# Start-up and set-up schedule of the DLRM tower kernel: operand and count of the idle tensor-engine products, split of the pair set-up, timing of the register loads

A Trainium2 kernel in raw Bass, reviewed for correctness before it was run.

## The reference

~~~python
import numpy as np
import jax
import jax.numpy as jnp
def _softmax(x, axis=-1):
    return jax.nn.softmax(x, axis=axis)
def _gelu(x):
    return jax.nn.gelu(x, approximate=True)
def _silu(x):
    return jax.nn.silu(x)
def _sigmoid(x):
    return jax.nn.sigmoid(x)
def _layernorm(x, axis=-1, eps=1e-05):
    m = jnp.mean(x, axis=axis, keepdims=True)
    v = jnp.var(x, axis=axis, keepdims=True)
    return (x - m) / jnp.sqrt(v + eps)
def _scatter_add(tgt, idx, src, axis=0):
    return tgt.at[idx].add(src)
def _segment_sum(src, seg, n):
    return jax.ops.segment_sum(src, seg, n)
kernel_name = 'mk_dlrm_tower_d1_rec_r8_a2825f'
def setup_inputs(seed: int=0):
    np.random.seed(seed)
    _w = jnp.asarray
    def _rec_inputs():
        import jax
        import jax.numpy as jnp
        _tk = jax.random.key(seed)
        dense_ctx = jax.random.normal(jax.random.fold_in(_tk, 190), (512, 16), jnp.float32)
        ids = jnp.stack([jax.random.randint(jax.random.fold_in(_tk, 200 + f), (512,), 0, v, jnp.int32) for f, v in enumerate([1250, 1250, 1250, 1250, 1000, 12500, 1250, 1000])], axis=1)
        tbl_0 = 0.05 * jax.random.normal(jax.random.fold_in(_tk, 500 + 0), (1250, 1024), jnp.float32)
        tbl_1 = 0.05 * jax.random.normal(jax.random.fold_in(_tk, 500 + 1), (1250, 1024), jnp.float32)
        tbl_2 = 0.05 * jax.random.normal(jax.random.fold_in(_tk, 500 + 2), (1250, 1024), jnp.float32)
        tbl_3 = 0.05 * jax.random.normal(jax.random.fold_in(_tk, 500 + 3), (1250, 1024), jnp.float32)
        tbl_4 = 0.05 * jax.random.normal(jax.random.fold_in(_tk, 500 + 4), (1000, 1024), jnp.float32)
        tbl_5 = 0.05 * jax.random.normal(jax.random.fold_in(_tk, 500 + 5), (12500, 1024), jnp.float32)
        tbl_6 = 0.05 * jax.random.normal(jax.random.fold_in(_tk, 500 + 6), (1250, 1024), jnp.float32)
        tbl_7 = 0.05 * jax.random.normal(jax.random.fold_in(_tk, 500 + 7), (1000, 1024), jnp.float32)
        _rk = jax.random.fold_in(_tk, 7)
        W_top1 = 0.0310087 * jax.random.normal(jax.random.fold_in(_tk, 801), (1040, 512), jnp.float32)
        W_top2 = 0.0441942 * jax.random.normal(jax.random.fold_in(_tk, 802), (512, 256), jnp.float32)
        W_top3 = 0.0625 * jax.random.normal(jax.random.fold_in(_tk, 803), (256, 1), jnp.float32)
        b_top1 = jnp.zeros((512,), jnp.float32)
        b_top2 = jnp.zeros((256,), jnp.float32)
        return (dense_ctx, ids, tbl_0, tbl_1, tbl_2, tbl_3, tbl_4, tbl_5, tbl_6, tbl_7, W_top1, b_top1, W_top2, b_top2, W_top3)
    dense_ctx, ids, tbl_0, tbl_1, tbl_2, tbl_3, tbl_4, tbl_5, tbl_6, tbl_7, W_top1, b_top1, W_top2, b_top2, W_top3 = _rec_inputs()
    def _L0_rec_setup():
        import jax, jax.numpy as jnp
        import numpy as np
        B, F, H = (1024, 8, 1024)
        def _linear_params(key, fan_in, fan_out):
            kw, kb = jax.random.split(key)
            w = jax.random.normal(kw, (fan_in, fan_out), dtype=jnp.float32) * 0.02
            b = jax.random.normal(kb, (fan_out,), dtype=jnp.float32) * 0.02
            return (w, b)
        key = jax.random.key(seed)
        ks = jax.random.split(key, 7)
        field_vectors = jax.random.normal(ks[0], (B, F, H), dtype=jnp.float32)
        Wn1, bn1 = _linear_params(ks[1], H, H)
        Wn2, bn2 = _linear_params(ks[2], H, H)
        Wa1, ba1 = _linear_params(ks[3], 2 * H, H)
        Wa2, ba2 = _linear_params(ks[4], H, H)
        Wo1, bo1 = _linear_params(ks[5], 2 * H, H)
        Wo2, bo2 = _linear_params(ks[6], H, H)
        not_idx = jnp.array([2, 3], dtype=jnp.int64)
        and_pairs = jnp.array([[0, 1], [2, 3]], dtype=jnp.int64)
        or_pairs = jnp.array([[4, 5]], dtype=jnp.int64)
        return {'field_vectors': field_vectors, 'Wn1': Wn1, 'bn1': bn1, 'Wn2': Wn2, 'bn2': bn2, 'Wa1': Wa1, 'ba1': ba1, 'Wa2': Wa2, 'ba2': ba2, 'Wo1': Wo1, 'bo1': bo1, 'Wo2': Wo2, 'bo2': bo2, 'not_idx': not_idx, 'and_pairs': and_pairs, 'or_pairs': or_pairs}
    _L0_rec_all = _L0_rec_setup()
    _L0_rec_in = {k: v for k, v in _L0_rec_all.items() if k in ('Wn1', 'bn1', 'Wn2', 'bn2', 'Wa1', 'ba1', 'Wa2', 'ba2', 'Wo1', 'bo1', 'Wo2', 'bo2', 'not_idx', 'and_pairs', 'or_pairs')}
    del _L0_rec_all
    return {'dense_ctx': dense_ctx, 'ids': ids, 'tbl_0': tbl_0, 'tbl_1': tbl_1, 'tbl_2': tbl_2, 'tbl_3': tbl_3, 'tbl_4': tbl_4, 'tbl_5': tbl_5, 'tbl_6': tbl_6, 'tbl_7': tbl_7, 'W_top1': W_top1, 'b_top1': b_top1, 'W_top2': W_top2, 'b_top2': b_top2, 'W_top3': W_top3, 'L0_rec_Wn1': _L0_rec_in['Wn1'], 'L0_rec_bn1': _L0_rec_in['bn1'], 'L0_rec_Wn2': _L0_rec_in['Wn2'], 'L0_rec_bn2': _L0_rec_in['bn2'], 'L0_rec_Wa1': _L0_rec_in['Wa1'], 'L0_rec_ba1': _L0_rec_in['ba1'], 'L0_rec_Wa2': _L0_rec_in['Wa2'], 'L0_rec_ba2': _L0_rec_in['ba2'], 'L0_rec_Wo1': _L0_rec_in['Wo1'], 'L0_rec_bo1': _L0_rec_in['bo1'], 'L0_rec_Wo2': _L0_rec_in['Wo2'], 'L0_rec_bo2': _L0_rec_in['bo2'], 'L0_rec_not_idx': _L0_rec_in['not_idx'], 'L0_rec_and_pairs': _L0_rec_in['and_pairs'], 'L0_rec_or_pairs': _L0_rec_in['or_pairs']}
def reference(dense_ctx, ids, tbl_0, tbl_1, tbl_2, tbl_3, tbl_4, tbl_5, tbl_6, tbl_7, W_top1, b_top1, W_top2, b_top2, W_top3, L0_rec_Wn1, L0_rec_bn1, L0_rec_Wn2, L0_rec_bn2, L0_rec_Wa1, L0_rec_ba1, L0_rec_Wa2, L0_rec_ba2, L0_rec_Wo1, L0_rec_bo1, L0_rec_Wo2, L0_rec_bo2, L0_rec_not_idx, L0_rec_and_pairs, L0_rec_or_pairs):
    import jax
    import jax.numpy as jnp
    def _L0_rec_ref(field_vectors, Wn1, bn1, Wn2, bn2, Wa1, ba1, Wa2, ba2, Wo1, bo1, Wo2, bo2, not_idx, and_pairs, or_pairs):
        import jax, jax.numpy as jnp
        import numpy as np
        B, F, H = (1024, 8, 1024)
        def _linear_params(key, fan_in, fan_out):
            kw, kb = jax.random.split(key)
            w = jax.random.normal(kw, (fan_in, fan_out), dtype=jnp.float32) * 0.02
            b = jax.random.normal(kb, (fan_out,), dtype=jnp.float32) * 0.02
            return (w, b)
        num_fields = field_vectors.shape[1]
        x_not = jnp.take(field_vectors, not_idx, axis=1)
        t = jnp.tanh(jax.nn.relu(x_not @ Wn1 + bn1) @ Wn2 + bn2)
        iv = field_vectors.at[:, not_idx, :].set(t)
        def pair_fuse(pairs, W1, b1, W2, b2):
            v = jnp.concatenate([jnp.take(iv, pairs[:, 0], axis=1), jnp.take(iv, pairs[:, 1], axis=1)], axis=-1)
            return jax.nn.relu(v @ W1 + b1) @ W2 + b2
        and_out = pair_fuse(and_pairs, Wa1, ba1, Wa2, ba2)
        or_out = pair_fuse(or_pairs, Wo1, bo1, Wo2, bo2)
        processed = jnp.zeros((num_fields,), dtype=field_vectors.dtype).at[and_pairs.reshape(-1)].set(1.0).at[or_pairs.reshape(-1)].set(1.0)
        remaining = 1.0 - processed
        sum_res = and_out.sum(axis=1) + or_out.sum(axis=1) + jnp.einsum('bfh,f->bh', iv, remaining)
        count = and_pairs.shape[0] + or_pairs.shape[0] + remaining.sum()
        return sum_res / count
    e = jnp.stack([tbl_0[ids[:, 0]], tbl_1[ids[:, 1]], tbl_2[ids[:, 2]], tbl_3[ids[:, 3]], tbl_4[ids[:, 4]], tbl_5[ids[:, 5]], tbl_6[ids[:, 6]], tbl_7[ids[:, 7]]], axis=1)
    z = _L0_rec_ref(e, L0_rec_Wn1, L0_rec_bn1, L0_rec_Wn2, L0_rec_bn2, L0_rec_Wa1, L0_rec_ba1, L0_rec_Wa2, L0_rec_ba2, L0_rec_Wo1, L0_rec_bo1, L0_rec_Wo2, L0_rec_bo2, L0_rec_not_idx, L0_rec_and_pairs, L0_rec_or_pairs)
    z = z.reshape(z.shape[0], -1)
    h = jnp.concatenate([z, dense_ctx], axis=1)
    h = jnp.maximum(h @ W_top1 + b_top1, 0.0)
    h = jnp.maximum(h @ W_top2 + b_top2, 0.0)
    y = h @ W_top3
    return y
_drawn_inputs = setup_inputs
def setup_inputs(seed=0):
    import zlib
    import numpy as np
    out = dict(_drawn_inputs(seed))
    spreads = {'b_top1': (0.0, 0.1), 'b_top2': (0.0, 0.1)}
    factors = {'tbl_0': 4.332,
     'tbl_1': 4.528,
     'tbl_2': 8.0,
     'tbl_3': 8.0,
     'tbl_4': 4.766,
     'tbl_5': 4.729,
     'L0_rec_Wn1': 8.0,
     'L0_rec_bn1': 8.0,
     'L0_rec_Wn2': 8.0,
     'L0_rec_bn2': 8.0,
     'L0_rec_Wa1': 2.948,
     'L0_rec_ba1': 3.815,
     'L0_rec_Wo1': 3.554,
     'L0_rec_bo1': 7.943,
     'L0_rec_Wo2': 2.855}
    for name, (base, spread) in spreads.items():
        noise = np.random.default_rng([zlib.crc32(name.encode()), seed]).standard_normal(out[name].shape)
        drawn = base * np.exp(spread * noise) if base else spread * noise
        out[name] = jnp.asarray(drawn.astype(out[name].dtype))
    for name, factor in factors.items():
        out[name] = (out[name] * factor).astype(out[name].dtype)
    return out
~~~

## The kernel before

This version passed the check below.

Parts that the change does not touch are left out, as marked.

~~~python
from contextlib import ExitStack
import concourse.bass as bass
from concourse import mybir
FP32 = mybir.dt.float32
FP32R = mybir.dt.float32r
INT32 = mybir.dt.int32
ALU = mybir.AluOpType
ACT = mybir.ActivationFunctionType
AX = mybir.AxisListType
P = 128
B = 512
F = 8
H = 1024
KT = H // P
Q = 4
QC = H // Q
GROUPS = B // 32
BT = B // P
D1, D2, DENSE = 512, 256, 16
DG = 32
TOP1_PIECES = D1 // P
SLOTS = 8
PAIR_SLOTS = SLOTS - 2
SLOT_BUF = [0, 1, 4, 5, 6, 7, 6, 7]
T0_BUF, T1_BUF = 0, 1
ROW_BUF, SETUP_BUF = 2, 7
V_BUF, Z_BUF, TOP_BUF, LAST_BUF = 4, 5, 6, 7
BN1, BN2, BA1, BO1, BA2, BO2, BT1, BT2, W3 = 0, 8, 16, 24, 32, 40, 48, 52, 54
COLS = 56
C_ROW4, C_ROW, C_FIELD, C_BUF = 0, 8, 16, 24
CONSTS = 32
I_TILE, I_PICK, I_GROUP = 0, BT * F, BT * F + SLOTS
INTS = I_GROUP + GROUPS * F
P1, P2, Q5, Q6, Q7, P4, Q3 = range(7)
ORDER = [(P1, P2, Q5, Q6, Q7, P4, Q3), (P1, P2, Q5, Q3, Q6, Q7, P4), (P1, P2, Q5, Q6, Q7, P4, Q3)]
BANK_A, BANK_B = 4, 0
IDLE_PRODUCTS = 18
def bank_of(m):
    return (m + 4) % 8
STAGE_ENTRY = [0, 7, 14]
STAGE_HALVES = [1, 1, 2]
OZ, Z, TOP = 28, 32, 40
ENTRIES = 42
QUARTERS_OF = [4] * OZ + [8] * (Z - OZ) + [4] * (ENTRIES - Z)
Z_PARTS = [(6, 0, 0), (6, 1, 0), (7, 0, 0), (7, 1, 0), (7, 1, 1), (7, 0, 1), (6, 1, 1), (6, 0, 1)]
KEPT_X = (Z + 4, Z + 5)
def x_slot(e):
    return 4 * (e % 2) if e < Z + 4 else 4 * ((e + 1) % 2)
FIRST = [sum(QUARTERS_OF[:e]) for e in range(ENTRIES + 1)]
QUARTERS = FIRST[ENTRIES]
PIECES = QUARTERS // 2 + 1
DENSE_K = 8 * KT + TOP1_PIECES
# ... lines 53 to 68 left out
LOADED = {P1: (0, 0), P2: (1, 0), Q7: (0, 1), Q3: (1, 1)}
ADDED = {Q5: (0, 1), Q6: (1, 1), Q7: (1, 1), P4: (1, 0)}
R_SLOT = 4
R_PIECES = [2 * e + h for s in range(3) for j in ORDER[s] if j in (P2, Q7, Q3) for half in range(STAGE_HALVES[s])
# ... lines 73 to 82 left out
RAW_LOADED, W_SUMMED = {}, {}
# ... lines 84 to 96 left out
KEPT = [{P1: "C11", P2: "C22", Q6: "C12", Q7: "C22"}, {P1: "C11", Q5: "C22", Q6: "C12"},
        {P1: "C11", Q6: "C12", Q7: "C22"}]
COMBINED = [{P2: ("C11", 9, 10), Q7: ("C22", 2, 3), Q3: ("C12", 1, 1)},
# ... lines 100 to 111 left out
            for m in range(4):
                if j in COMBINED[s] and FIRST[e] + m + COMBINED[s][j][1 + step] == t:
                    found.append((s, j, m))
    return found
SUMS_AT = {
    (0, S1, 0): (4, 5), (0, S2, 0): (7, 8), (0, S3, 0): (11, 12), (0, S4, 0): (14, 15),
    (1, S1, 0): (28, 29), (1, S3, 0): (30, 31), (1, S2, 0): (32, 33), (1, S4, 0): (34, 36),
    (2, S1, 0): (65, 67), (2, S1, 1): (68, 71), (2, S3, 0): (72, 74), (2, S2, 0): (75, 76),
    (2, S3, 1): (76, 77), (2, S2, 1): (79, 80), (2, S4, 0): (81, 82), (2, S4, 1): (83, 84),
}
SUMS = sorted((t, key, i) for key, at in SUMS_AT.items() for i, t in enumerate(at))
SUM_COUNT = {(*key, i): n + 1 for n, (t, key, i) in enumerate(SUMS)}
SPLIT_AT = {1: (2, 3), 2: (2, 3), 13: (2, 3), TOP: (0, 1)}
TURNS_AT = {1: (3, 4), 2: (13, 15, 17, 19), 3: (22, 23, 25, 27), 4: (35, 37, 39, 41),
            5: (55, 56, 59, 60), 6: (95, 99, 103, 107), 7: (111, 112, 117, 119)}
def sum_done(s, which, half, kk):
    return max(SUM_COUNT[s, which, half, i] for i in range(2)) if s == 0 else SUM_COUNT[s, which, half, kk]
def dlrm_tower(nc, table, ints, weights, cols, consts, identity, dense_t, w_dense, out, zero_row):
    table_quarters = table.rearrange("v (q c) -> (v q) c", q=Q)
    with ExitStack() as ctx:
        def sb(name, shape, dt):
            return ctx.enter_context(nc.sbuf_tensor(name, shape, dt))
        def sem(name):
            return ctx.enter_context(nc.semaphore(name))
        XR = sb("XR", [P, 8, KT, B], FP32)
        XO = sb("XO", [P, 8, 2, B], FP32R)
        WO = sb("WO", [P, 2, 2, 1024], FP32R)
        WR = sb("WR", [P, 7, 1024], FP32)
        ident = sb("ident", [P, P], FP32R)
        col = sb("col", [P, COLS], FP32)
        rows0 = sb("rows0", [P, 2, BT], INT32)
        rows = sb("rows", [P, SLOTS - 1, GROUPS], INT32)
        rows_rest = sb("rows_rest", [P, BT, F], INT32)
        tab = sb("tab", [P, 8], INT32)
        inv = sb("inv", [P, 1], FP32)
        wti = sb("wti", [P, 2], FP32)
        final_bias = sb("final_bias", [P, KT], FP32)
        PS = ctx.enter_context(nc.psum_tensor("PS", [P, KT, B], FP32))
        XO_f = XO[:, :, :, :].rearrange("p k s b -> p k s b")
        WO_t = WO[:, :, :, :].rearrange("p r s (m k c) -> p r s m k c", m=2, k=4)
        def flat(buf):
            return XR[:, buf, :, :].rearrange("p k b -> p (k b)")
        setup_f = flat(SETUP_BUF)
        at = [0]
        def scratch(n):
            at[0] += n
            return setup_f[:, at[0] - n:at[0]]
        int_in = scratch(INTS).bitcast(INT32)
        cst = scratch(CONSTS)
        ident_in = scratch(P)
        row4 = scratch(GROUPS * F)
        row_t = scratch(BT * F)
        prod_t = scratch(2 * BT * F)
        rows_f = scratch((SLOTS - 1) * GROUPS)
        rows0_f = scratch(2 * BT)
        hot = scratch(SLOTS * F)
        in_pair, rest, is_not, wx, tmp8 = (scratch(F) for _ in range(5))
        both = scratch(2 * PAIR_SLOTS * F)
# ... lines 170 to 173 left out
        wt = scratch(2)
        same = scratch(1)
        cnt = scratch(1)
        prods = scratch((SLOTS - 1) * GROUPS * F)
        def rest_tile(b):
            k = 2 * (b % 2)
            return XR[:, V_BUF + b // 2, k:k + 2, :].rearrange("p k b -> p (k b)")
        Lf = flat(LAST_BUF)
        dense_raw = Lf[0:3 * DG, 0:B + D1]
        dense_x, dense_w = XO[0:3 * DG, KT - 1, 0, :], XO[0:3 * DG, KT - 1, 1, :]
        h2 = [Lf[:, 2 * B + B * k:3 * B + B * k] for k in range(D2 // P)]
        y_sb = Lf[0:1, 4 * B:5 * B]
        ints_in, consts_in, ident_in_done, cols_in, dense_in, out_done = (
            sem(n) for n in ("ints_in", "consts_in", "ident_in", "cols_in", "dense_in", "out_done"))
        chain = sem("chain")
        rows0_ready, rows1_ready, rows2_ready, ident_ready, setup_done = (
            sem(n) for n in ("rows0_ready", "rows1_ready", "rows2_ready", "ident_ready", "setup_done"))
        x0_in = [sem(f"x0_in{b}") for b in range(BT)]
        x0_turned, x0_raw = sem("x0_turned"), sem("x0_raw")
        x1_in = [sem(f"x1_in{b}") for b in range(2)]
        x1_turned, x1_raw = sem("x1_turned"), sem("x1_raw")
        raw_in = [sem(f"raw_in{r}") for r in range(7)]
        w_sum = [sem(f"w_sum{r}") for r in range(7)]
        w_hi, w_lo = sem("w_hi"), sem("w_lo")
        x_hi, x_lo = sem("x_hi"), sem("x_lo")
        quarter = sem("quarter")
        field_in = {(s, h): sem(f"field_in{s}_{h}") for s in range(2, SLOTS) for h in range(2)}
        field1_in = [sem(f"field1_in{i}") for i in range(2)]
        turned = sem("turned")
        t1_sum, t1_copy, sums = sem("t1_sum"), sem("t1_copy"), sem("sums")
        kept, dve_ev, pair_sums = sem("kept"), sem("dve_ev"), sem("pair_sums")
        c_out = {c: sem(f"{c}_out") for c in ("C11", "C12", "C21", "C22")}
        or_out, zr_ready, z_out = sem("or_out"), sem("zr_ready"), sem("z_out")
        rest_in = [sem(f"rest_in{b}") for b in range(BT)]
        z_part, rest_turned, rest_added = sem("z_part"), sem("rest_turned"), sem("rest_added")
        dense_zero, dense_hi, dense_lo = sem("dense_zero"), sem("dense_hi"), sem("dense_lo")
        top1_out, top_hi, top_lo = sem("top1_out"), sem("top_hi"), sem("top_lo")
        top2_done, h2_ready, y_done, y_ready = (sem(n) for n in ("top2_done", "h2_ready", "y_done", "y_ready"))
        def turned_count(slot, h):
            return 2 if slot == 1 else 4 * (slot - 2) + 2 * h + 4
# ... lines 214 to 221 left out
        def z_place(k):
            return (k + 4) % 8
        def source(e, kk, regs):
            k = 2 * kk
            if e < OZ:
                s, j, half = stage_of(e), product_of(e), half_of(e)
                if s == 2 and j in (P1, P2, P4):
                    slot = (2 if j in (P1, P2) else 4) + half
                    k0 = k + (4 if j == P1 else 0)
                    return XR[:, bass.ds(regs[slot], 1), k0:k0 + 2, :].rearrange("p o k b -> p (o k) b")
                buf, k0 = operand_place(s, j, half)
                return XR[:, buf, k0 + k:k0 + k + 2, :]
            if e < Z:
                slot, k0 = 6 + (e - OZ) // 2, 4 * (e % 2) + k
                return XR[:, bass.ds(regs[slot], 1), k0:k0 + 2, :].rearrange("p o k b -> p (o k) b")
            if e < TOP:
                matrix, kh, _ = Z_PARTS[e - Z]
# ... lines 239 to 252 left out
        BIAS = [BN1, BN2, BA1]
        FUNC = [ACT.Relu, ACT.Tanh, ACT.Relu]
# ... lines 255 to 257 left out
        def x0_bank(pair):
            return PS[:, pair, :].rearrange("p (k b) -> p k b", k=2)
        def pair_regs(eng, slots):
            return {s: eng.value_load(tab[0:1, s - 2:s - 1], min_val=0, max_val=7) for s in slots}
        def k_half(e, kh):
# ... lines 263 to 323 left out
        def _(pool):
            pool.wait_ge(rows0_ready, 1)
            for b in range(BT):
                pool.indirect_dma_start(flat(ROW_BUF)[:, H * b:H * (b + 1)], None, table,
# ... lines 328 to 357 left out
            def add_piece(s, j, h, half=0):
                e = entry_of(s, j, half)
                before = None if j == Q7 else entry_of(s, {Q5: P1, Q6: Q5, P4: Q6}[j], half)
                add_quadrant(2 * e + h, None if before is None else 2 * before + h)
            pool.wait_ge(rows1_ready, 1)
            for i in range(2):
                gather_quarter(i)
            for h in range(2):
                add_piece(0, Q6, h)
            pool.wait_ge(rows2_ready, 1)
            gather_half(2, 0)
            for h in range(2):
# ... lines 370 to 375 left out
            gather_half(3, 1)
            pool.wait_ge(setup_done, 1)
            gather_half(4, 0)
            for h in range(2):
# ... lines 380 to 420 left out
        def _(act):
# ... lines 422 to 472 left out
            def evacuate(t):
                e = max(i for i in range(ENTRIES) if FIRST[i] <= t)
                m = t - FIRST[e]
                if e < OZ:
# ... lines 477 to 479 left out
                    if j in KEPT[s]:
# ... lines 481 to 485 left out
                        bank = (BANK_B if j in (P2, Q5) else BANK_A) + m
                        nc.scalar.activation(place(s, KEPT[s][j], m), PS[:, bank, :], ACT.Copy).then_inc(kept, 1)
                    elif j == P4:
                        act.wait_ge(quarter, t + 1)
# ... lines 490 to 495 left out
                elif e == Z - 1:
                    act.wait_ge(quarter, t + 1)
                    if m == 0:
                        act.wait_ge(pair_sums, KT)
                    nc.scalar.activation(XR[:, 3, m, :], PS[:, bank_of(m), :], ACT.Relu,
                                         bias=col[:, BO1 + m:BO1 + m + 1])\
                        .then_inc(or_out, 1)
                elif e == TOP + 1:
                    act.wait_ge(quarter, t + 1)
                    nc.scalar.activation(XR[:, TOP_BUF, m, :], PS[:, bank_of(m), :], ACT.Relu,
                                         bias=col[:, BT1 + m:BT1 + m + 1])\
                        .then_inc(top1_out, 1)
                    act.wait_ge(top1_out, m + 1)
                    nc.scalar.activation(XO[:, 4 + m, 0, :], XR[:, TOP_BUF, m, :], ACT.Copy).then_inc(top_hi, 1)
            split_w(0)
            split_w(1)
            def x0_hi(h, pair):
                act.wait_ge(x0_turned, x0_done(h, pair))
                nc.scalar.activation(XO[:, 2 * pair:2 * pair + 2, 0, half_batch(h)], x0_bank(pair), ACT.Copy)\
                    .then_inc(x_hi, 1)
            def x0_keep(h, pair):
# ... lines 517 to 535 left out
            act.wait_ge(cols_in, 16)
            regs = {}
            for e in range(ENTRIES):
                n_q = QUARTERS_OF[e]
                split_at = SPLIT_AT.get(e, (1, 2))
                for m in range(n_q):
# ... lines 542 to 549 left out
                    for kk in range(2):
                        if m == split_at[kk] and 2 <= e + 1 < ENTRIES:
                            split_x(e + 1, kk)
                    if t == 2:
                        for pair in range(4):
                            act.wait_ge(x1_turned, x0_done(0, pair))
                            nc.scalar.activation(XR[:, 1, 2 * pair:2 * pair + 2, half_batch(0)], x0_bank(pair),
                                                 ACT.Copy).then_inc(x1_raw, 1)
                    if t:
                        evacuate(t - 1)
                    activate_later(t)
                    if t == 4:
                        for h in range(2):
                            act.wait_ge(t1_sum, h + 1)
                            nc.scalar.activation(WR[:, 2 + h, :], WR[:, h, :], ACT.Copy).then_inc(t1_copy, 1)
                    if t == 24:
                        act.wait_ge(setup_done, 1)
                        regs.update(pair_regs(act, range(2, SLOTS)))
            evacuate(QUARTERS - 1)
            for n in range(D2 // P):
                act.wait_ge(top2_done, n + 1)
                nc.scalar.activation(h2[n], PS[:, n, :], ACT.Relu, bias=col[:, BT2 + n:BT2 + n + 1])\
                    .then_inc(h2_ready, 1)
            act.wait_ge(y_done, 1)
            nc.scalar.activation(y_sb, PS[0:1, 2, :], ACT.Copy).then_inc(y_ready, 1)
        @block.vector
        def _(dve):
            links = [0]
            def link(ins):
                links[0] += 1
                ins.then_inc(chain, 1)
                dve.wait_ge(chain, links[0])
            V_ = nc.vector
            gf = "p (g f) -> p g f"
            sf = "p (s f) -> p s f"
            hot_sf = hot.rearrange(sf, f=F)
            row4_gf = row4.rearrange(gf, f=F)
            row_bf = row_t.rearrange(gf, f=F)
            dve.wait_ge(ints_in, 16)
            dve.wait_ge(consts_in, 16)
            V_.tensor_tensor(hot_sf, int_in[:, I_PICK:I_PICK + SLOTS].unsqueeze(2).broadcast_to([P, SLOTS, F]),
                             cst[:, C_FIELD:C_FIELD + F].unsqueeze(1).broadcast_to([P, SLOTS, F]), ALU.is_equal)
            link(V_.tensor_tensor(row_bf, int_in[:, I_TILE:I_TILE + BT * F].rearrange(gf, f=F),
                                  cst[:, C_ROW:C_ROW + F].unsqueeze(1).broadcast_to([P, BT, F]), ALU.add))
            for s in range(2):
                last = V_.tensor_tensor(prod_t[:, BT * F * s:BT * F * (s + 1)].rearrange(gf, f=F), row_bf,
                                        hot_sf[:, s, :].unsqueeze(1).broadcast_to([P, BT, F]), ALU.mult)
            link(last)
            link(V_.tensor_reduce(rows0_f, prod_t.rearrange(gf, f=F), AX.X, ALU.add))
            V_.tensor_copy(rows0[:, :, :].rearrange("p s b -> p (s b)"), rows0_f).then_inc(rows0_ready, 1)
            link(V_.scalar_tensor_tensor(out=row4_gf, in0=int_in[:, I_GROUP:I_GROUP + GROUPS * F].rearrange(gf, f=F),
                                         scalar=float(Q), in1=cst[:, C_ROW4:C_ROW4 + F].unsqueeze(1)
                                         .broadcast_to([P, GROUPS, F]), op0=ALU.mult, op1=ALU.add))
            def slot_rows(first, n):
# ... lines 604 to 610 left out
                return V_.tensor_copy(rows[:, first - 1:first - 1 + n, :].rearrange("p s g -> p (s g)"), rows_f[:, a:b])
            slot_rows(1, 1).then_inc(rows1_ready, 1)
            dve.wait_ge(ident_in_done, 16)
            V_.tensor_copy(ident[:, :], ident_in).then_inc(ident_ready, 1)
            def split_w(n):
                dve.wait_ge(w_hi, n + 1)
                V_.tensor_tensor(WO[:, n % 2, 1, :], WR[:, raw_slot(n), :], WO[:, n % 2, 0, :].bitcast(FP32),
                                 ALU.subtract).then_inc(w_lo, 1)
            def x0_lo(h, pair):
                dve.wait_ge(x_hi, x0_done(h, pair))
                k = slice(2 * pair, 2 * pair + 2)
                V_.tensor_tensor(XO[:, k, 1, half_batch(h)], x0_bank(pair),
                                 XO[:, k, 0, half_batch(h)].bitcast(FP32), ALU.subtract).then_inc(x_lo, 1)
            split_w(0)
            split_w(1)
            slot_rows(2, 6).then_inc(rows2_ready, 1)
            for h in range(2):
                x0_lo(h, 0)
                x0_lo(h, 1)
                if h:
                    for i in range(2):
                        dve.wait_ge(raw_in[2 + i], 16)
                        V_.tensor_tensor(WR[:, i, :], WR[:, i, :], WR[:, 2 + i, :], ALU.add).then_inc(t1_sum, 1)
                x0_lo(h, 2)
                x0_lo(h, 3)
            def setup_rest():
                V_.tensor_reduce(in_pair, hot[:, 2 * F:].rearrange("p (s f) -> p f s", f=F), AX.X, ALU.max)
                link(V_.tensor_tensor(is_not, hot[:, 0:F], hot[:, F:2 * F], ALU.max))
                V_.tensor_scalar(wx, is_not, -1.0, 1.0, ALU.mult, ALU.add)
                link(V_.tensor_scalar(rest, in_pair, -1.0, 1.0, ALU.mult, ALU.add))
                V_.tensor_reduce(cnt, rest, AX.X, ALU.add)
                link(V_.tensor_tensor(wx, wx, rest, ALU.mult))
                V_.scalar_tensor_tensor(out=prod_t[:, 0:BT * F].rearrange(gf, f=F), in0=row_bf, scalar=-float(zero_row),
                                        in1=wx.unsqueeze(1).broadcast_to([P, BT, F]), op0=ALU.add, op1=ALU.mult)
                link(V_.tensor_scalar(cnt, cnt, 1.0, float(PAIR_SLOTS // 2), ALU.mult, ALU.add))
                V_.tensor_scalar(rows_rest[:, :, :], prod_t[:, 0:BT * F].rearrange(gf, f=F), 1.0, float(zero_row), ALU.mult, ALU.add)
                V_.reciprocal(inv[:, :], cnt)
                for j in range(2):
                    V_.tensor_tensor(both[:, j * PAIR_SLOTS * F:(j + 1) * PAIR_SLOTS * F].rearrange(sf, f=F),
                                     hot_sf[:, 2:, :], hot_sf[:, j, :].unsqueeze(1).broadcast_to([P, PAIR_SLOTS, F]),
                                     ALU.mult)
                    V_.tensor_tensor(wt_prod[:, j * F:(j + 1) * F], hot_sf[:, j, :], rest, ALU.mult)
                V_.tensor_copy(buf_f, cst[:, C_BUF:C_BUF + PAIR_SLOTS])
                link(V_.tensor_tensor(tmp8, hot_sf[:, 0, :], hot_sf[:, 1, :], ALU.mult))
                V_.tensor_reduce(sel, both.rearrange("p (n f) -> p n f", f=F), AX.X, ALU.add)
                V_.tensor_reduce(wt, wt_prod.rearrange("p (n f) -> p n f", f=F), AX.X, ALU.add)
                link(V_.tensor_reduce(same, tmp8, AX.X, ALU.add))
                for j, t_buf in enumerate((T0_BUF, T1_BUF)):
                    link(V_.tensor_scalar(buf_d, buf_f, -1.0, float(t_buf), ALU.mult, ALU.add))
                    link(V_.tensor_tensor(buf_d, buf_d, sel[:, j * PAIR_SLOTS:(j + 1) * PAIR_SLOTS], ALU.mult))
                    if j == 0:
                        V_.tensor_scalar(same, same, -1.0, 1.0, ALU.mult, ALU.add)
                    else:
# ... lines 664 to 667 left out
                dve.wait_ge(cols_in, 16)
                link(V_.scalar_tensor_tensor(out=final_bias[:, :], in0=col[:, BA2:BA2 + KT], scalar=2.0,
                                             in1=col[:, BO2:BO2 + KT], op0=ALU.mult, op1=ALU.add))
                V_.tensor_scalar(final_bias[:, :], final_bias[:, :], inv[:, 0:1], None, ALU.mult).then_inc(setup_done, 1)
            def split_x(e, kk):
                if e in KEPT_X:
                    return
                s1 = x_slot(e) + 2 * kk
                dve.wait_ge(x_hi, x_done(e, kk))
                hi, lo = XO[:, s1:s1 + 2, 0, :].bitcast(FP32), XO[:, s1:s1 + 2, 1, :]
                if e < OZ and product_of(e) in (Q6, Q7):
                    V_.scalar_tensor_tensor(out=lo, in0=source(e, kk, regs), scalar=-1.0, in1=hi, op0=ALU.mult,
                                            op1=ALU.subtract).then_inc(x_lo, 1)
                else:
                    V_.tensor_tensor(lo, source(e, kk, regs), hi, ALU.subtract).then_inc(x_lo, 1)
            def turn(slot, i):
                if slot == 1:
# ... lines 685 to 695 left out
                V_.transpose(XR[:, SLOT_BUF[slot], :, b:b + 128].rearrange("p k (g b) -> p g k b", b=32),
                             staging(slot, h)[:, 1024 * (i % 2):1024 * (i % 2 + 1)]
                             .rearrange("p (g h k) -> p g k h", g=4, k=KT)).then_inc(turned, 1)
            def of_slot(slot, k):
                return XR[:, bass.ds(regs[slot], 1), k:k + 2, :].rearrange("p o k b -> p (o k) b")
            def operand_sum(s, which, half, i):
                def made(w, part):
                    dve.wait_ge(sums, SUM_COUNT[s, w, half, part])
                if s == 0:
# ... lines 705 to 707 left out
                    if which == S1:
                        if i == 0:
                            dve.wait_ge(x1_raw, x0_done(0, 3))
                        else:
                            dve.wait_ge(turned, turned_count(1, 1))
                    elif which == S3:
                        dve.wait_ge(x0_raw, x0_done(i, 1))
                    elif which == S4:
# ... lines 716 to 744 left out
            def combine(t):
                for s, j, m in combined_in(t, 0):
# ... lines 747 to 749 left out
                    if which == "C11":
                        dve.wait_ge(kept, kept_count(s, P1, m))
                        if P2 in KEPT[s]:
                            dve.wait_ge(kept, kept_count(s, P2, m))
                            two = place(s, KEPT[s][P2], m)
                    elif which == "C12":
                        dve.wait_ge(kept, kept_count(s, Q6, m))
                        one, two, op = two, one, ALU.subtract
                    elif Q5 in KEPT[s]:
                        dve.wait_ge(kept, kept_count(s, Q5, m))
                        two, op = PS[:, BANK_A + m, :], ALU.subtract
                    else:
                        dve.wait_ge(kept, kept_count(s, Q7, m))
# ... lines 763 to 765 left out
            def evacuate(t):
# ... lines 767 to 770 left out
                if e in (Z + 3, TOP - 1):
                    dve.wait_ge(quarter, t + 1)
                    k = m
                    if e == TOP - 1:
                        k = 4 + m
                        dve.wait_ge(rest_added, k + 1)
                    V_.scalar_tensor_tensor(out=XR[:, Z_BUF, z_place(k), :], in0=PS[:, bank_of(k), :], scalar=inv[:, 0:1],
                                            in1=XR[:, 0, k, :], op0=ALU.mult, op1=ALU.add)\
                        .then_inc(z_part if e == Z + 3 else z_out, 1)
                elif e == TOP + 1:
                    dve.wait_ge(top_hi, m + 1)
                    V_.tensor_tensor(XO[:, 4 + m, 1, :], XR[:, TOP_BUF, m, :], XO[:, 4 + m, 0, :].bitcast(FP32),
                                     ALU.subtract).then_inc(top_lo, 1)
            def add_rest(k):
                dve.wait_ge(rest_turned, k + 1)
                to = XR[:, Z_BUF, z_place(k), :] if k < 4 else XR[:, 0, k, :]
                if k < 4:
                    dve.wait_ge(z_part, k + 1)
                V_.scalar_tensor_tensor(out=to, in0=PS[:, bank_of(k % 4), :], scalar=inv[:, 0:1], in1=to,
                                        op0=ALU.mult, op1=ALU.add).then_inc(rest_added, 1)
            def pair_sum(t):
# ... lines 792 to 798 left out
                V_.tensor_tensor(place(2, c, m), place(2, c, m), place(2, other, m), ALU.add).then_inc(pair_sums, 1)
            regs = {}
            for e in range(ENTRIES):
                split_at = SPLIT_AT.get(e, (1, 2))
                for m in range(QUARTERS_OF[e]):
                    t = FIRST[e] + m
                    if t == FIRST[TOP + 1]:
                        for i, to in enumerate((dense_x, dense_w)):
                            lo = slice(DG * (i + 1), DG * (i + 2))
                            dve.wait_ge(dense_hi, i + 1)
                            V_.tensor_tensor(to[lo, :], dense_raw[lo, B * i:B * (i + 1)], to[lo, :].bitcast(FP32),
                                             ALU.subtract).then_inc(dense_lo, 1)
                    if t:
                        evacuate(t - 1)
                    combine(t)
                    if t and t % 2 == 0:
                        split_w(t // 2 + 1)
                    for kk in range(2):
                        if m == split_at[kk] and 2 <= e + 1 < ENTRIES:
                            split_x(e + 1, kk)
                    if t >= 2:
                        pair_sum(t - 2)
                    if t == 12:
                        setup_rest()
                    for slot, at in TURNS_AT.items():
                        for i in range(len(at)):
                            if at[i] == t:
                                turn(slot, i)
                    for at, key, i in SUMS:
                        if at == t:
                            operand_sum(*key, i)
                    if t == 24:
                        dve.wait_ge(setup_done, 1)
                        regs.update(pair_regs(dve, range(2, SLOTS)))
                    if e in (TOP - 2, TOP - 1):
                        add_rest(4 * (e - TOP + 2) + m)
                    if FIRST[Z] <= t < FIRST[Z] + 8:
                        k = t - FIRST[Z]
                        if k == 0:
                            dve.wait_ge(x_lo, x_done(Z - 1, 1))
                            V_.memset(dense_raw, 0.0).then_inc(dense_zero, 1)
                        V_.tensor_scalar(XR[:, 0, k, :], XR[:, 0, k, :], wti[:, 0:1], final_bias[:, k:k + 1],
                                         ALU.mult, ALU.add).then_inc(zr_ready, 1)
                        dve.wait_ge(zr_ready, 2 * k + 1)
                        V_.scalar_tensor_tensor(out=XR[:, 0, k, :], in0=XR[:, 1, k, :], scalar=wti[:, 1:2],
                                                in1=XR[:, 0, k, :], op0=ALU.mult, op1=ALU.add).then_inc(zr_ready, 1)
            evacuate(QUARTERS - 1)
        @block.tensor
        def _(pe):
            def product(bank, slot, i, x0, first, last, before_k=None, cols=slice(0, B)):
                for k in range(4):
                    if before_k is not None:
                        before_k(k)
                    for n, (ws, xs) in enumerate(((0, 0), (0, 1), (1, 0))):
                        mm = nc.tensor.matmul(PS[:, bank, cols], WO_t[:, slot, ws, i, k, :], XO[:, x0 + k, xs, cols],
                                              start=first and k == 0 and n == 0, stop=last and k == 3 and n == 2,
                                              skip_group_check=True)
                return mm
            def dense_part(m):
                if m == 0:
                    pe.wait_ge(dense_lo, 2)
                return nc.tensor.matmul(PS[:, bank_of(m), :], dense_w[:, P * m:P * (m + 1)], dense_x,
                                        start=False, stop=True, skip_group_check=True)
            def entry(e, first, last, bank_free, and_then=None, mh=0):
                for m in range(QUARTERS_OF[e]):
                    t = FIRST[e] + m
                    if t % 2 == 0:
                        pe.wait_ge(w_lo, t // 2 + 1)
                    if first:
                        bank_free(m)
                    mm = product(bank_of(4 * mh + m), t // 2 % 2, t % 2, x_slot(e), first, last,
                                 (lambda k: k % 2 or pe.wait_ge(x_lo, x_done(e, k // 2))) if m == 0 else None)
                    if and_then is not None:
                        mm = and_then(m)
                    mm.then_inc(quarter, 1)
            pe.wait_ge(ident_ready, 1)
            def turn_rows(rows_, b, k):
                tile = rows_[:, H * b:H * (b + 1)].rearrange("p (c k) -> p k c", k=KT)
                at = 256 * (k % 2) + P * (b % 2)
                return nc.tensor.transpose(PS[:, k // 2, at:at + P], tile[:, k, :], ident[:, :].bitcast(FP32))
            def keep_running(n):
                for _ in range(n):
                    nc.tensor.matmul(PS[:, KT - 1, 0:P], ident[:, :], ident[:, :], start=True, stop=True)
            keep_running(IDLE_PRODUCTS)
            for b in range(2):
                pe.wait_ge(x0_in[b], 16)
                for k in range(4):
                    turn = turn_rows(flat(ROW_BUF), b, k)
                    if b and k % 2:
                        turn.then_inc(x0_turned, 1)
                keep_running(2)
            for k in range(4, KT):
                for b in range(2):
                    turn = turn_rows(flat(ROW_BUF), b, k)
                if k % 2:
                    turn.then_inc(x0_turned, 1)
            keep_running(2)
            def turn_second_half(first):
                for k in range(first, first + 4):
                    if k % 2 == 0:
                        pe.wait_ge(x0_raw, x0_done(0, k // 2))
                    for b in range(2, BT):
                        pe.wait_ge(x0_in[b], 16)
                        turn = turn_rows(flat(ROW_BUF), b, k)
                    if k % 2:
                        turn.then_inc(x0_turned, 1)
# ... lines 905 to 913 left out
            for e in range(OZ):
                s, j, half = stage_of(e), product_of(e), half_of(e)
                def bank_ready(m, s=s, j=j):
                    if j == P1 and s:
                        pe.wait_ge(c_out["C21"], 4 * (s - 1) + m + 1)
                    elif j == P2 and s == 0:
                        pe.wait_ge(x1_raw, x0_done(0, m))
                    elif j == P2:
                        pe.wait_ge(dve_ev, ev_count(s - 1, "C12", m))
                    elif j == Q5 and P2 in KEPT[s]:
                        pe.wait_ge(kept, kept_count(s, P2, m))
                    elif j == Q5:
                        pe.wait_ge(dve_ev, ev_count(s, "C11", m))
                    elif j == Q6:
                        pe.wait_ge(kept, kept_count(s, P1, m))
                    elif j == Q7:
                        pe.wait_ge(kept, kept_count(s, Q6, m))
                    elif j == P4 and Q7 in KEPT[s]:
                        pe.wait_ge(kept, kept_count(s, Q7, m))
                    elif j == Q3 and Q5 in KEPT[s]:
                        pe.wait_ge(kept, kept_count(s, Q5, m))
                    elif j in (P4, Q3):
                        pe.wait_ge(dve_ev, ev_count(s, "C22", m))
                fresh = j in (P1, P2, Q5) and half == 0
                x0, bank0 = 4 * (e % 2), BANK_B if j in (P2, Q5, Q3) else BANK_A
                if e == 0:
                    for i in range(2):
                        for m in range(4):
                            if i == 0 and m % 2 == 0:
                                pe.wait_ge(w_lo, m // 2 + 1)
                            def x0_there(k, i=i):
                                if k % 2 == 0:
                                    pe.wait_ge(x_lo, x0_done(i, k // 2))
                            mm = product(bank0 + m, m // 2, m % 2, x0, i == 0, True,
                                         x0_there if m == 0 else None, half_batch(i))
                            if i == 1:
                                mm.then_inc(quarter, 1)
                            if (i, m) == (0, 1):
                                turn_second_half(0)
                            elif (i, m) == (1, 0):
                                turn_second_half(4)
                            elif (i, m) == (1, 1):
                                turn_second_field(0)
                            elif (i, m) == (1, 2):
# ... lines 958 to 984 left out
            for e in range(Z, TOP):
# ... lines 986 to 996 left out
                entry(e, e in (Z, Z + 4), e in (Z + 3, TOP - 1), lambda m, mh=mh: pe.wait_ge(or_out, 4 * mh + m + 1),
                      None, mh)
            entry(TOP, True, False, lambda m: pe.wait_ge(rest_added, 4 + m + 1))
            entry(TOP + 1, False, False, no_wait, dense_part)
            last = PIECES - 1
# ... lines 1002 to 1016 left out
def kernel(**inputs):
# ... lines 1018 to 1023 left out
    zero_row = int(starts[-1])
    def cut(w, m_tiles=KT):
        return w.reshape(P, KT, P, m_tiles).transpose(3, 0, 1, 2).reshape(m_tiles, P, KT * P)
    wa1, wo1 = a["L0_rec_Wa1"], a["L0_rec_Wo1"]
# ... lines 1028 to 1042 left out
    arrays = {
        "table": np.concatenate([*tables, np.zeros((1, H), np.float32)]),
        "ints": np.concatenate([by_tile, np.broadcast_to(picks, (P, SLOTS)), np.tile(by_group, (Q, 1))], axis=1),
# ... lines 1046 to 1054 left out
    for name, x in arrays.items():
        arrays[name] = x = np.ascontiguousarray(x)
        args.append(nc.dram_tensor(name, x.shape, mybir.dt.from_np(x.dtype), kind="ExternalInput").ap())
    out = nc.dram_tensor("out", (B, 1), FP32, kind="ExternalOutput").ap()
# ... lines 1059 to 1062 left out
~~~

## The change

The idle products that keep the tensor engine's clock up should begin at once instead of waiting for the identity matrix to arrive by DMA. They now multiply a small block of zeros, which the vector engine clears as its first instruction in a part of `XO` not yet in use. There are more of them, and a batch fills the gap between the first two row tiles. The vector engine's set-up is cut into two parts at quarters 9 and 12, and the dynamic buffer registers are loaded two at a time at quarters 38, 40 and 42, so that no single quarter carries all of that work.

~~~diff
--- before.py
+++ after.py
@@ -33,9 +33,9 @@
 INTS = I_GROUP + GROUPS * F
 P1, P2, Q5, Q6, Q7, P4, Q3 = range(7)
 ORDER = [(P1, P2, Q5, Q6, Q7, P4, Q3), (P1, P2, Q5, Q3, Q6, Q7, P4), (P1, P2, Q5, Q6, Q7, P4, Q3)]
 BANK_A, BANK_B = 4, 0
-IDLE_PRODUCTS = 18
+IDLE_PRODUCTS, IDLE_BETWEEN = 44, 8
 def bank_of(m):
     return (m + 4) % 8
 STAGE_ENTRY = [0, 7, 14]
 STAGE_HALVES = [1, 1, 2]
@@ -123,8 +123,9 @@
 SUM_COUNT = {(*key, i): n + 1 for n, (t, key, i) in enumerate(SUMS)}
 SPLIT_AT = {1: (2, 3), 2: (2, 3), 13: (2, 3), TOP: (0, 1)}
 TURNS_AT = {1: (3, 4), 2: (13, 15, 17, 19), 3: (22, 23, 25, 27), 4: (35, 37, 39, 41),
             5: (55, 56, 59, 60), 6: (95, 99, 103, 107), 7: (111, 112, 117, 119)}
+REGS_AT = {38: (2, 3), 40: (4, 5), 42: (6, 7)}
 def sum_done(s, which, half, kk):
     return max(SUM_COUNT[s, which, half, i] for i in range(2)) if s == 0 else SUM_COUNT[s, which, half, kk]
 def dlrm_tower(nc, table, ints, weights, cols, consts, identity, dense_t, w_dense, out, zero_row):
     table_quarters = table.rearrange("v (q c) -> (v q) c", q=Q)
@@ -146,8 +147,9 @@
         inv = sb("inv", [P, 1], FP32)
         wti = sb("wti", [P, 2], FP32)
         final_bias = sb("final_bias", [P, KT], FP32)
         PS = ctx.enter_context(nc.psum_tensor("PS", [P, KT, B], FP32))
+        idle = XO[:, KT - 1, 1, 0:P]
         XO_f = XO[:, :, :, :].rearrange("p k s b -> p k s b")
         WO_t = WO[:, :, :, :].rearrange("p r s (m k c) -> p r s m k c", m=2, k=4)
         def flat(buf):
             return XR[:, buf, :, :].rearrange("p k b -> p (k b)")
@@ -185,10 +187,10 @@
         y_sb = Lf[0:1, 4 * B:5 * B]
         ints_in, consts_in, ident_in_done, cols_in, dense_in, out_done = (
             sem(n) for n in ("ints_in", "consts_in", "ident_in", "cols_in", "dense_in", "out_done"))
         chain = sem("chain")
-        rows0_ready, rows1_ready, rows2_ready, ident_ready, setup_done = (
-            sem(n) for n in ("rows0_ready", "rows1_ready", "rows2_ready", "ident_ready", "setup_done"))
+        idle_ready, rows0_ready, rows1_ready, rows2_ready, ident_ready, setup_done = (
+            sem(n) for n in ("idle_ready", "rows0_ready", "rows1_ready", "rows2_ready", "ident_ready", "setup_done"))
         x0_in = [sem(f"x0_in{b}") for b in range(BT)]
         x0_turned, x0_raw = sem("x0_turned"), sem("x0_raw")
         x1_in = [sem(f"x1_in{b}") for b in range(2)]
         x1_turned, x1_raw = sem("x1_turned"), sem("x1_raw")
@@ -561,11 +563,11 @@
                     if t == 4:
                         for h in range(2):
                             act.wait_ge(t1_sum, h + 1)
                             nc.scalar.activation(WR[:, 2 + h, :], WR[:, h, :], ACT.Copy).then_inc(t1_copy, 1)
-                    if t == 24:
+                    if t in REGS_AT:
                         act.wait_ge(setup_done, 1)
-                        regs.update(pair_regs(act, range(2, SLOTS)))
+                        regs.update(pair_regs(act, REGS_AT[t]))
             evacuate(QUARTERS - 1)
             for n in range(D2 // P):
                 act.wait_ge(top2_done, n + 1)
                 nc.scalar.activation(h2[n], PS[:, n, :], ACT.Relu, bias=col[:, BT2 + n:BT2 + n + 1])\
@@ -584,8 +586,9 @@
             sf = "p (s f) -> p s f"
             hot_sf = hot.rearrange(sf, f=F)
             row4_gf = row4.rearrange(gf, f=F)
             row_bf = row_t.rearrange(gf, f=F)
+            V_.memset(idle.bitcast(FP32), 0.0).then_inc(idle_ready, 1)
             dve.wait_ge(ints_in, 16)
             dve.wait_ge(consts_in, 16)
             V_.tensor_tensor(hot_sf, int_in[:, I_PICK:I_PICK + SLOTS].unsqueeze(2).broadcast_to([P, SLOTS, F]),
                              cst[:, C_FIELD:C_FIELD + F].unsqueeze(1).broadcast_to([P, SLOTS, F]), ALU.is_equal)
@@ -632,9 +635,9 @@
                         dve.wait_ge(raw_in[2 + i], 16)
                         V_.tensor_tensor(WR[:, i, :], WR[:, i, :], WR[:, 2 + i, :], ALU.add).then_inc(t1_sum, 1)
                 x0_lo(h, 2)
                 x0_lo(h, 3)
-            def setup_rest():
+            def rest_setup():
                 V_.tensor_reduce(in_pair, hot[:, 2 * F:].rearrange("p (s f) -> p f s", f=F), AX.X, ALU.max)
                 link(V_.tensor_tensor(is_not, hot[:, 0:F], hot[:, F:2 * F], ALU.max))
                 V_.tensor_scalar(wx, is_not, -1.0, 1.0, ALU.mult, ALU.add)
                 link(V_.tensor_scalar(rest, in_pair, -1.0, 1.0, ALU.mult, ALU.add))
@@ -644,8 +647,9 @@
                                         in1=wx.unsqueeze(1).broadcast_to([P, BT, F]), op0=ALU.add, op1=ALU.mult)
                 link(V_.tensor_scalar(cnt, cnt, 1.0, float(PAIR_SLOTS // 2), ALU.mult, ALU.add))
                 V_.tensor_scalar(rows_rest[:, :, :], prod_t[:, 0:BT * F].rearrange(gf, f=F), 1.0, float(zero_row), ALU.mult, ALU.add)
                 V_.reciprocal(inv[:, :], cnt)
+            def pair_setup():
                 for j in range(2):
                     V_.tensor_tensor(both[:, j * PAIR_SLOTS * F:(j + 1) * PAIR_SLOTS * F].rearrange(sf, f=F),
                                      hot_sf[:, 2:, :], hot_sf[:, j, :].unsqueeze(1).broadcast_to([P, PAIR_SLOTS, F]),
                                      ALU.mult)
@@ -817,20 +821,22 @@
                         if m == split_at[kk] and 2 <= e + 1 < ENTRIES:
                             split_x(e + 1, kk)
                     if t >= 2:
                         pair_sum(t - 2)
-                    if t == 12:
-                        setup_rest()
                     for slot, at in TURNS_AT.items():
                         for i in range(len(at)):
                             if at[i] == t:
                                 turn(slot, i)
                     for at, key, i in SUMS:
                         if at == t:
                             operand_sum(*key, i)
-                    if t == 24:
+                    if t == 9:
+                        rest_setup()
+                    elif t == 12:
+                        pair_setup()
+                    if t in REGS_AT:
                         dve.wait_ge(setup_done, 1)
-                        regs.update(pair_regs(dve, range(2, SLOTS)))
+                        regs.update(pair_regs(dve, REGS_AT[t]))
                     if e in (TOP - 2, TOP - 1):
                         add_rest(4 * (e - TOP + 2) + m)
                     if FIRST[Z] <= t < FIRST[Z] + 8:
                         k = t - FIRST[Z]
@@ -870,24 +876,25 @@
                                  (lambda k: k % 2 or pe.wait_ge(x_lo, x_done(e, k // 2))) if m == 0 else None)
                     if and_then is not None:
                         mm = and_then(m)
                     mm.then_inc(quarter, 1)
-            pe.wait_ge(ident_ready, 1)
             def turn_rows(rows_, b, k):
                 tile = rows_[:, H * b:H * (b + 1)].rearrange("p (c k) -> p k c", k=KT)
                 at = 256 * (k % 2) + P * (b % 2)
                 return nc.tensor.transpose(PS[:, k // 2, at:at + P], tile[:, k, :], ident[:, :].bitcast(FP32))
             def keep_running(n):
                 for _ in range(n):
-                    nc.tensor.matmul(PS[:, KT - 1, 0:P], ident[:, :], ident[:, :], start=True, stop=True)
+                    nc.tensor.matmul(PS[:, KT - 1, 0:P], idle, idle, start=True, stop=True)
+            pe.wait_ge(idle_ready, 1)
             keep_running(IDLE_PRODUCTS)
+            pe.wait_ge(ident_ready, 1)
             for b in range(2):
                 pe.wait_ge(x0_in[b], 16)
                 for k in range(4):
                     turn = turn_rows(flat(ROW_BUF), b, k)
                     if b and k % 2:
                         turn.then_inc(x0_turned, 1)
-                keep_running(2)
+                keep_running(IDLE_BETWEEN if b == 0 else 2)
             for k in range(4, KT):
                 for b in range(2):
                     turn = turn_rows(flat(ROW_BUF), b, k)
                 if k % 2:
~~~

## The check

The check is the build for the chip, then a run in the instruction-level simulator with its race detector on. The run must end, and the outputs must be finite and agree with the reference within bounds. The ways it can end:

A. it passes
B. a data race: two accesses to the same memory (SBUF, PSUM or DRAM) that nothing orders, a PSUM bank conflict among them
C. a semaphore race: a wait that different increments can meet, or an increment or clear that is not ordered with a wait and can change what the wait sees
D. deadlock or hang: instructions wait on each other for ever, whether the build finds the cycle, the simulator stops, or the run times out
E. NaN or inf turns up in an output or on the way
F. wrong values: finite, but they differ from the reference by more than the check allows
G. a read of memory that was never written or still holds another tile's data, or an access out of bounds
H. the build refuses the kernel: no space, an operand or instruction that the hardware rules do not allow, or a check of the builder such as low-precision accumulation
I. the chip stops the program with an error

## The review, before the run

**Least trusted: the lifetime of `idle`.** The old products read `ident`, a private buffer that is not written again after its one copy. The new ones read `idle = XO[:, KT - 1, 1, 0:P]`, which is live operand storage: `XO` slot 7, low part, columns 0 to 127.

The first later writer is `x0_lo(0, 3)` on the vector engine. It writes `XO[:, k, 1, half_batch(h)]` with `k = slice(6, 8)`. `x0_bank` has two runs of 256 columns, and `turn_rows` puts tiles 0 and 1 at 0 and 128 of each run. So `half_batch(0)` must be columns 0 to 255, which covers all of `idle`.

What orders that write after the tensor engine's reads? `x0_lo(0, 3)` waits on `x_hi`, which the scalar engine raises after `act.wait_ge(x0_turned, x0_done(h, pair))`. The first half raises `x0_turned` four times: k = 1 and 3 in the b = 1 trip, then k = 5 and 7. Pair 3 therefore needs only the fourth increment, attached to the k = 7 transpose.

The idle calls against that edge:
- 44 at the start, 8 after b = 0, 2 after b = 1: all precede the k = 7 transpose in the PE stream. Matmuls complete in program order, so these are covered.
- The unchanged `keep_running(2)` directly after the `for k in range(4, KT)` loop: it is issued after the fourth increment and carries no increment of its own.

Those last two matmuls read `idle` as both operands. The chain k = 7 transpose, `x0_turned` = 4, `x0_hi(0, 3)`, `x_hi` = 4, `x0_lo(0, 3)` says nothing about them. The next PE increment of `x0_turned` is in `turn_second_half(0)`, and only second-half pairs need it. `x_hi` is counted in pair order, so `x0_hi(0, 3)` cannot come after a second-half pair. The vector engine has no other wait on PE before this write. This is an unordered read and write of SBUF. Values would not suffer, since bank 7 is restarted by the first real product with `start=True`, but a race detector has no reason to excuse it.

**Dtype of the clear.** `V_.memset(idle.bitcast(FP32), 0.0)` writes fp32 bytes that a float32r matmul consumes. The visible `XO` writes and the `ident` copy produce float32r. A builder rule about float32r producers could refuse this. Zero needs no rounding, so numerics are fine.

**Initialisation.** The memset covers all 128 partitions and 128 columns. `pe.wait_ge(idle_ready, 1)` precedes the first read, and one increment meets one wait.

**Identity.** `pe.wait_ge(ident_ready, 1)` still comes before the first `turn_rows`.

**PSUM.** Idle products write bank 7. The transposes and `x0_bank` reads use banks 0 to 3. Bank 7 is next written by PE itself in program order. Safe.

**Set-up split.** `rest_setup` at t = 9 makes `rest`, `cnt`, `inv` and `rows_rest`. `pair_setup` at t = 12 reads `hot` and `rest`, and `rest` was closed by a `link`. `links[0]` follows program order across both parts. `setup_done` still ends the second part, so its waiters get everything. Only the t = 12 operand sum now precedes the pair part, and it waits on nothing the pair part produces.

**Scratch in buffer 7.** The pair part still precedes the t = 13 turn, and slot 5's first turn into buffer 7 is at t = 55.

**Registers.** Slots 2 to 7 are loaded by t = 42. The first dynamic `source` is the split for entry 14, during entry 13, whose first quarter is t = 52. Stage-2 sums begin at t = 65. No key is missing on the visible paths. Both engines wait for `setup_done` at each load.

**Deadlock.** The memset depends on nothing, and `setup_done` is produced at t = 12, long before t = 38. No cycle found.

Chances: A 7%, B 75%, C 1%, D 2%, E 1%, F 1%, G 1%, H 11%, I 1%.

Forecast: B

## The result

The version failed with a data race.

~~~text
RaceCondition: Single-core race (core 0)
WRITE(XO) without proper synchronization with prior op READ(XO) which is PE instruction #72, but this WRITE is only synchronized with PE instructions through #70.
Prior Instruction I-2806 :  PE Matmult out=[dt.float32@PS_set+3584:[[4096, 128], [1, 128]]] in=[dt.float32r@XO_set+7680:[[8192, 128], [1, 128]], dt.float32r@XO_set+7680:[[8192, 128], [1, 128]]] start_tensor_calc=True stop_tensor_calc=True tile_size=(128, 128) tile_position=(0, 0) 
Current Instruction I-1771 : DVE TensorTensor wait:S[x_hi]>=4 out=[dt.float32r@XO_set+6656:[[8192, 128], [1024, 2], [1, 256]]] in=[dt.float32@PS_set+1536:[[4096, 128], [1, 512]], dt.float32@XO_set+6144:[[8192, 128], [1024, 2], [1, 256]]] op=AluOpType.subtract  update:S[x_lo]++1
~~~

## The repair

A later version passed the same check. Against the failing version:

~~~diff
--- before.py
+++ after.py
@@ -142,19 +142,19 @@
         col = sb("col", [P, COLS], FP32)
         rows0 = sb("rows0", [P, 2, BT], INT32)
         rows = sb("rows", [P, SLOTS - 1, GROUPS], INT32)
         rows_rest = sb("rows_rest", [P, BT, F], INT32)
         tab = sb("tab", [P, 8], INT32)
         inv = sb("inv", [P, 1], FP32)
         wti = sb("wti", [P, 2], FP32)
         final_bias = sb("final_bias", [P, KT], FP32)
         PS = ctx.enter_context(nc.psum_tensor("PS", [P, KT, B], FP32))
-        idle = XO[:, KT - 1, 1, 0:P]
+        idle = XO[:, KT - 1, 1, 256:256 + P]
         XO_f = XO[:, :, :, :].rearrange("p k s b -> p k s b")
         WO_t = WO[:, :, :, :].rearrange("p r s (m k c) -> p r s m k c", m=2, k=4)
         def flat(buf):
             return XR[:, buf, :, :].rearrange("p k b -> p (k b)")
         setup_f = flat(SETUP_BUF)
         at = [0]
         def scratch(n):
             at[0] += n
             return setup_f[:, at[0] - n:at[0]]
~~~

## Why

The fault lies in the place given to the block of zeros: `idle = XO[:, KT - 1, 1, 0:P]`. One unchanged call reads it too late.

**The overlap.** A partition of `XO` holds 8 × 2 × 512 = 8192 elements, so `idle` starts at 7 × 1024 + 512 = 7680 and ends at 7807. The message shows the PE operand at `XO_set+7680` with 128 columns. The DVE instruction writes from 6656 in two runs of 256, 1024 apart: 6656 to 6911 and 7680 to 7935. That is `x0_lo(0, 3)`, the low part of slots 6 and 7 for the first half of the batch. Its second run covers all of `idle`.

**The missing order.** Count the PE matmuls and transposes from 1:
- `keep_running(IDLE_PRODUCTS)`: 1 to 44
- b = 0: four transposes, 45 to 48, then eight idle products, 49 to 56
- b = 1: four transposes, 57 to 60, then two idle products, 61 and 62
- `for k in range(4, KT)`: eight transposes, 63 to 70
- the unchanged `keep_running(2)` after that loop: 71 and 72

The fourth `turn.then_inc(x0_turned, 1)` sits on the k = 7, b = 1 transpose, number 70. The scalar engine waits for it before the copy that brings `x_hi` to 4. The DVE instruction waits on `S[x_hi]>=4`. That chain vouches for PE work through 70 and no further, while 71 and 72 still read `idle` as both operands. The message gives exactly these numbers: a read in #72, and a write synchronised only through #70.

Before the change the same two products read `ident`, which is not rewritten after its one copy in the printed code. The call was harmless then. The new operand gave it a later writer.

**The repair.** It changes one line: `idle = XO[:, KT - 1, 1, 256:256 + P]`. The block now lies at 7936 to 8063, just past the 7935 where `x0_lo(0, 3)` ends. Its next writer in the printed start-up code is `x0_lo(1, 3)`, for the second half of the batch. That write needs `x_hi` from `x0_hi(1, 3)`, which waits for a higher `x0_turned` count. In the printed code those increments come from `turn_second_half(0)` and `turn_second_half(4)`, issued after the first real products and so after 71 and 72 in the PE stream. The waits that already exist now cover the idle reads. This is a cure, not a silencing: the conflicting bytes no longer meet, and the later write is ordered.

**What has no part in it.** The counts 44 and 8 only shift the numbering. The `idle_ready` semaphore and the moved `ident_ready` wait order what they should. The split into `rest_setup` and `pair_setup` and the `REGS_AT` loads stay as they are in the version that passed. So does the fp32 `memset` feeding a float32r matmul, and the builder took it.

**Not settled.** The bodies of `x0_done` and `half_batch` are left out. The wait value 4 and the 256-column runs come from the message, while the value for `x0_done(1, 3)` is inferred. Dropping the trailing `keep_running(2)` or giving `idle` its own buffer should also remove the race (not run).

## On a chip

Wrong output is unlikely, by the code: the two late products would at worst multiply partly overwritten zeros into columns 0 to 127 of bank 7, and the first real product there begins with `start=True`, which the Trainium skill's page "PSUM — Partial Sum Buffer" describes as an overwrite with cleared bits. The two products write PSUM and not `XO`, so the DVE's data should stand. The missing order is real all the same; no chip run is shown.

## The review in hindsight

The review named the fault and its letter. The deciding step was to ask, for every idle call, whether it comes before or after the increment that releases the next writer of `idle`. It found three groups of idle products ahead of the k = 7 transpose. It then saw that the last `keep_running(2)` "is issued after the fourth increment and carries no increment of its own".

It also derived the range of `half_batch(0)` from the transpose layout, although that definition is left out. The message's 256-column runs at 6656 and 7680 confirm it.

Its second worry, the fp32 clear of a float32r operand, did not come true. The repaired version keeps that line and passes, and the review had rated it well below the race.

## What to carry to other kernels

When filler work moves from a private buffer to borrowed storage, list every reader of the borrowed bytes, including calls the diff leaves alone, and find the first later writer. A semaphore increment vouches for its engine's own work at most up to the instruction that carries it, so filler issued after the increment that is waited for is not covered by that wait. Choosing a region whose next writer already waits for a later instruction of the filler's engine can close the gap without a new semaphore, where that engine completes such instructions in program order.
